# A change to a kernel

A Trainium2 kernel in raw Bass. Each change is traced through the code before it is run; then its result is given, and at the end why.

## The inputs

From the reference program:

~~~python
kernel_name = 'mk_sandwich_d2_jaxref_r4_b7c72c'
~~~

The reference program's inputs, by name, type and shape:

~~~text
L0_attn_x: float32 [8, 512, 512]
L0_ffn_factors: float32 [8, 512, 512]
L0_ffn_bias: float32 [512]
L1_attn_norm_scale: float32 [512]
L1_attn_split_scale: float32 [512]
L1_attn_Wq: float32 [512, 512]
L1_attn_Wk: float32 [128, 512]
L1_attn_Wv: float32 [128, 512]
L1_attn_Wo: float32 [512, 512]
L1_ffn_gate_w: float32 [1408, 512]
L1_ffn_up_w: float32 [1408, 512]
L1_ffn_down_w: float32 [512, 1408]
L1_ffn_gate_s: float32 [1408]
L1_ffn_up_s: float32 [1408]
L1_ffn_down_s: float32 [512]
~~~

## The kernel

This version passes the check below. Parts that the changes do not touch are left out, as marked.

~~~python
from contextlib import ExitStack
import concourse.bass as bass
from concourse import mybir
P = 128
B = 8
N = 512
T = N // P
HEADS = 8
GROUPS = 2
DH = 64
HPG = HEADS // GROUPS
INTER = 1408
IT = INTER // P
# ... lines 14 to 27 left out
def rows_of(dram, b):
    if isinstance(b, int):
        return dram[b, :, :].rearrange("(t p) n -> p t n", p=P)
    return dram[bass.ds(b, 1), :, :].rearrange("a (t p) n -> p (a t) n", p=P)
# ... lines 32 to 35 left out
        last = nc.tensor.matmul(out, lhsT, rhs, start=(n == 0), stop=(n == len(pairs) - 1))
# ... lines 37 to 67 left out
class FirstNorm:
    def __init__(self, nc, s, stack, name):
        def sb(what, shape):
            return stack.enter_context(nc.sbuf_tensor(f"{name}_{what}", shape, F32, side="right"))
        def sem(what):
            return s.stack.enter_context(nc.semaphore(f"{name}_{what}"))
        self.bn, self.mv = sb("bn", [P, T, 6]), sb("mv", [P, T, 2])
        self.ve, self.rs, self.shift = sb("ve", [P, T]), sb("rs", [P, T]), sb("shift", [P, T])
        self.own_bn, self.stats = sem("own_bn"), sem("stats")
        self.pool_step, self.scales = sem("pool_step"), sem("scales")
# ... lines 78 to 89 left out
def attention_and_map(nc, s, resident, x_in, xt_in, factors, bias, x_out, attention_buffers, following):
    if True:
        def sb(name, shape, dt=F32):
            return resident.enter_context(nc.sbuf_tensor(name, shape, dt))
        def sem(name):
            return s.stack.enter_context(nc.semaphore("a0_" + name))
        s.x = sb("x_resident", [P, B * T, N])
        s.factor_sum = sb("factor_sum", [P, T, N])
        x_scaled = sb("x_scaled", [P, T, N])
# ... lines 99 to 109 left out
        rs = sb("rs", [P, T])
# ... lines 111 to 137 left out
        context = [s.banks.enter_context(nc.psum_tensor(f"context{i}", [P, N], F32)) for i in range(T)]
# ... lines 139 to 143 left out
        first_stats, first_scaled = sem("first_stats"), sem("first_scaled")
        pool_step, scales = sem("pool_step"), sem("scales")
        scaled_ready, xh_ready, xl_ready = sem("scaled_ready"), sem("xh_ready"), sem("xl_ready")
# ... lines 147 to 157 left out
        def map_sem(name):
            return s.stack.enter_context(nc.semaphore("f0_" + name))
# ... lines 160 to 167 left out
        m_normed, m_added = map_sem("normed"), map_sem("added")
        stored = [map_sem(f"stored{b}") for b in range(B)]
# ... lines 170 to 173 left out
        g, rest = s.g, s.first_map
        def block_at(t):
            return slice(t * P, (t + 1) * P)
        block = s.block
        @block.sync
        def _(sp):
            def load_x(b):
                sp.dma_start(s.x[:, b * T:(b + 1) * T, :], rows_of(x_in, b)).then_inc(x_loaded, 16)
            def load_half(b, h):
                if b > 0:
                    sp.wait_ge(xtl_ready, (b - 1) * T + 2 * h + 2)
                sp.dma_start(xt[:, 2 * h:2 * h + 2, :],
                             rows_of(xt_in, b)[:, 2 * h:2 * h + 2, :]).then_inc(xt_loaded[h], 16)
            for t in range(T):
                sp.dma_start(s.x[:, t, :], rows_of(x_in, 0)[:, t, :]).then_inc(first_x_loaded[t], 16)
            for b in range(B):
# ... lines 190 to 197 left out
                if b == 0:
                    sp.dma_start(s.factor_sum[:, :, :], rows_of(factors, 0)).then_inc(factor_loaded, 16)
            sp.dma_start(bias_rows[:, :], bias.partition_broadcast(P)).then_inc(bias_loaded, 16)
            sp.wait_ge(ctx_ready, B * T)
# ... lines 202 to 210 stand in the diff
                        fetch_piece(s, sp, n)
# ... lines 212 to 221 stand in the diff
                half = slice(2 * h, 2 * h + 2)
                pool.wait_ge(first_stats, h + 1)
                nc.gpsimd.tensor_scalar(raw_eps[:, 0, half], mv[:, half, 1], EPS, EPS, ALU.add, ALU.mult)
                row_scales(nc, s, pool, mv[:, half, :], ve[:, half], rs[:, half], shift[:, half],
                           s.minus_half[:, half], pool_step, h * 2).then_inc(first_scaled if h == 0 else scales, 1)
            def scales_of(b):
                pool.wait_ge(stats, b)
                nc.gpsimd.tensor_scalar(raw_eps[:, b % T, :], mv[:, :, 1], EPS, EPS, ALU.add, ALU.mult)
# ... lines 230 to 242 stand in the diff
                pool.wait_ge(inv_ready, b * T + t + 1)
                nc.gpsimd.tensor_scalar(prob[:, t, :], prob[:, t, :], inv_sum[:, p * T + t:p * T + t + 1],
                                        1.0, ALU.mult, ALU.mult).then_inc(prob_ready, 1)
            def output_scales(b, h):
                half = slice(2 * h, 2 * h + 2)
                pool.wait_ge(ostats, b * 2 + h + 1)
                nc.gpsimd.tensor_tensor(ove[:, half], omv[:, half, 1], raw_eps[:, b % T, half], ALU.add)
                nc.gpsimd.tensor_scalar(oshift[:, half], omv[:, half, 0], -1.0, None, ALU.mult).then_inc(opool, 1)
                pool.wait_ge(opool, b * 4 + h * 2 + 1)
                nc.gpsimd.tensor_tensor(ors[:, half], ove[:, half], s.minus_half[:, half], ALU.pow).then_inc(opool, 1)
                pool.wait_ge(opool, b * 4 + h * 2 + 2)
                nc.gpsimd.tensor_tensor(oshift[:, half], oshift[:, half], ors[:, half], ALU.mult).then_inc(oscales, 1)
# ... lines 255 to 275 left out
            def map_add(b, t):
                pool.wait_ge(m_normed, b * T + t + 1)
                x = s.x[:, b * T + t, :]
# ... lines 279 to 285 stand in the diff
                if b >= 2:
                    output_scales(b - 2, 1)
# ... lines 288 to 292 left out
                if first:
                    scaled_x(1, (0,))
# ... lines 295 to 346 left out
        def _(act):
# ... lines 348 to 356 left out
            def copy_upper(b, t):
                act.wait_ge(scored, b * T + t + 1)
                nc.scalar.copy(upper[t][:, :], score[t % 2][:, (t + 1) * P:]).then_inc(copied, 1)
# ... lines 360 to 393 left out
            def map_hi(b, p, t):
                act.wait_ge(m_turn_ready, b * T + t + 1)
                if t == 0 and b == 1:
                    act.wait_ge(ctx_ready, (B - 1) * T)
                if t == 0 and b >= 2:
                    act.wait_ge(mix_ready, (b - 1) * T)
                nc.scalar.copy(m_xth[p][:, :, block_at(t)], blocks_of(m_turned[t % 2][:, :])).then_inc(m_hi_ready, 1)
            def map_norm(b, t):
# ... lines 402 to 405 left out
                else:
                    act.wait_ge(m_added, (b - 1) * T + t + 1)
# ... lines 408 to 410 left out
                hi_of_xn(0, 0, t)
            def body(b, p, first, last):
# ... lines 413 to 421 stand in the diff
                if b >= 2:
                    norm(b - 2, 2)
                exp(b, p, 0)
                copy_upper(b, 1)
# ... lines 426 to 430 left out
                copy_upper(b, 2)
# ... lines 432 to 455 left out
                elif not first:
# ... lines 457 to 462 left out
                if last:
# ... lines 464 to 473 stand in the diff
            norm(B - 1, 1)
# ... lines 475 to 477 left out
            def query_weights_hi(k):
                if k == 0:
                    act.wait_ge(g.features_ready, 2)
                    act.wait_ge(stored[0], 16)
                nc.scalar.activation(g.wqh[:, k, :], s.prob[:, k, :], ACT.Identity,
                                     scale=s.feature[:, 3, k:k + 1]).then_inc(g.wq_hi, 1)
            def key_value_weights_hi(k):
                if k == 0:
                    act.wait_ge(stored[2], 16)
# ... lines 487 to 504 left out
        def _(dve):
# ... lines 506 to 525 left out
            def lo_of_xn(b, p, t):
                dve.wait_ge(scaled_ready, b * T + t + 1)
                dve.wait_ge(xh_ready, b * T + t + 1)
                nc.vector.scalar_tensor_tensor(out=xl[p][:, t, :], in0=x_scaled[:, t, :], scalar=shift[:, t:t + 1],
                                               in1=xh[p][:, t, :].bitcast(F32), op0=ALU.add,
                                               op1=ALU.subtract).then_inc(xl_ready, 1)
# ... lines 532 to 541 left out
            def inverse(b, p, t):
                dve.wait_ge(exp_ready, b * T + t + 1)
                nc.vector.reciprocal(inv_sum[:, p * T + t:p * T + t + 1],
                                     row_sum[:, p * T + t:p * T + t + 1]).then_inc(inv_ready, 1)
# ... lines 546 to 582 left out
            def mixed_of(b, t):
# ... lines 584 to 588 left out
                nc.vector.scalar_tensor_tensor(out=mixed[:, t, :], in0=mix[t][:, :], scalar=RANK ** -0.5,
                                               in1=bias_rows[:, :], op0=ALU.mult, op1=ALU.add).then_inc(mixed_ready, 1)
# ... lines 591 to 601 left out
                last.then_inc(m_ostats, 1)
            for h in range(2):
# ... lines 604 to 611 stand in the diff
                if last:
                    map_tile_stats(0, 0)
# ... lines 614 to 640 left out
                if last:
                    dve.wait_ge(weights, 1)
                    nc.vector.tensor_tensor(ml[:, :, :], s.factor_sum[:, :, :], mh[:, :, :].bitcast(F32),
                                            ALU.subtract).then_inc(weights, 1)
                else:
                    lo_of_xn(b + 1, 1 - p, 0)
                inverse(b, p, 2)
                if not last:
                    lo_of_xn(b + 1, 1 - p, 1)
                if not first:
                    output_stats(b - 1, 1)
                lo_of_prob(b, p, 0)
                if first:
# ... lines 654 to 668 stand in the diff
                    output_stats(b - 1, 2)
                lo_of_xt(b, p, 2)
# ... lines 671 to 756 left out
                map_body(b, b % 2)
            rest.mixed_of, rest.tile_output_stats, rest.output_stats = mixed_of, map_tile_output_stats, map_output_stats
# ... lines 759 to 767 stand in the diff
                    pe.wait_ge(copied, b * (T - 1) + t)
                for r in range(t):
# ... lines 770 to 777 stand in the diff
                                               stop=(k == T - 1 and r is xl))
                own.then_inc(scored, 1)
            def turn(b, p, g, first):
# ... lines 781 to 783 left out
                for k in range(T):
                    last = nc.tensor.transpose(turned[g % 2][:, block_at(k)], prob[:, g, block_at(k)], s.identity[:, :])
# ... lines 786 to 816 left out
            def map_turn(b, p, t):
# ... lines 818 to 822 left out
                for k in range(T):
                    last = nc.tensor.transpose(m_turned[t % 2][:, block_at(k)], m_xn[p][:, t, block_at(k)],
                                               s.identity[:, :])
                last.then_inc(m_turn_ready, 1)
            def mixes(b, p, t):
# ... lines 828 to 833 left out
                if b > 0:
                    pe.wait_ge(mixed_ready, (b - 1) * T + t + 1)
# ... lines 836 to 841 stand in the diff
            contexts(B - 1, (B - 1) % 2, 0)
            map_turn(0, 0, 2)
# ... lines 844 to 852 left out
def prepare(nc, s):
    s.identity = s.stack.enter_context(nc.sbuf_tensor("identity", [P, P], F32))
# ... lines 855 to 859 left out
    with nc.Block() as block:
        @block.gpsimd
        def _(pool):
# ... lines 863 to 865 left out
            nc.gpsimd.memset(s.identity[:, :], 0.0).then_inc(zeroed, 1)
# ... lines 867 to 879 left out
STATS = (17, 18, 21, 22)
SCALES = (31, 0)
# ... lines 882 to 888 stand in the diff
BY_MAP = sum(MAP_PIECES) + LAST_MAP_PIECES
assert BY_MAP + sum(len(steps) for steps in STEP_PIECES) == PIECES
# ... lines 891 to 897 left out
def side_schedule():
    shares, end = [], {}
    waiting = [(name, 1 if name[0] == "h" or name == "v" else 3 * T) for name in NAMES]
    at = room = 0
    for u in range(UNITS):
        shares.append([])
        room = min(room, 0) + (SHARE_BESIDE_OUT if (u - OUT_LAG) % T < 2 else SHARE if u < 6 * T else SHARE_AT_END)
        while waiting and room >= 0.5:
# ... lines 906 to 913 left out
            step = min(count - at, max(1, int(room / cost + 0.5)))
# ... lines 915 to 936 left out
def side_use(b, name):
    if isinstance(b, int) and b <= 0:
        return AHEAD + b * len(SPLIT) + SPLIT.index(name)
    j = NAMES.index(name)
    if isinstance(b, int) and b >= B - 1 and name[0] == "w":
        missing = [n for n in NAMES[:j] if n in SPLIT and (b == B or n not in IN_LAST)]
        j -= len(missing) + (len(SPLIT) - len(IN_LAST) if b == B else 0)
    return b * len(NAMES) + (AHEAD - T + j)
def side_split(b, name):
    return b * len(SPLIT) + (AHEAD + SPLIT.index(name) + 1)
# ... lines 947 to 954 left out
    return not drain and (not last or name in IN_LAST)
# ... lines 956 to 971 left out
def attention_fetch(nc, s, stack, norm_scale, split_scale, wq_t, wk_t, wv_t, wo_t, x_in):
    def sb(name, shape):
        return stack.enter_context(nc.sbuf_tensor("g_" + name, shape, F32, side="right"))
    s.prob = sb("prob", [P, T, N])
    s.total = sb("total", [P, T, N])
    s.out_sum = sb("out_sum", [P, T, N])
# ... lines 978 to 980 left out
    s.piece_read, s.lo_step, s.lo_turned = [
        s.stack.enter_context(nc.semaphore("f1_" + name)) for name in ("piece_read", "lo_step", "lo_turned")]
# ... lines 983 to 994 left out
def attention_tensors(nc, s, stack):
    def sb(name, shape, dt=F32):
        return stack.enter_context(nc.sbuf_tensor("g_" + name, shape, dt))
# ... lines 998 to 1004 left out
    g.oh, g.ol = sb("oh", [P, T, N], F32R), sb("ol", [P, T, N], F32R)
    g.h, g.xn = sb("h", [P, 2, N]), sb("xn", [P, 2, N])
    g.kh, g.kl = sb("kh", [P, 2, GROUPS, N], F32R), sb("kl", [P, 2, GROUPS, N], F32R)
# ... lines 1008 to 1022 left out
    def sem(name):
        return s.stack.enter_context(nc.semaphore("a1_" + name))
# ... lines 1025 to 1028 left out
def grouped_attention(nc, s, x_in, x_out, gated, norm_in):
    if True:
        def sem(name):
            return s.stack.enter_context(nc.semaphore("a1_" + name))
        own, rest = s.g, s.first_map
        wqh, wql, wkh, wkl, wvh, wvl = own.wqh, own.wql, own.wkh, own.wkl, own.wvh, own.wvl
        woh, wol, hth, htl, res, h, q = own.woh, own.wol, own.hth, own.htl, own.res, own.h, own.q
        kh, kl, v, pth, ptl, oh, ol = own.kh, own.kl, own.v, own.pth, own.ptl, own.oh, own.ol
        v_lo_part, xn, v_turned = own.v_lo_part, own.xn, own.v_turned
        x, prob, total, out_sum, feature = s.x_pair, s.prob, s.total, s.out_sum, s.feature
# ... lines 1039 to 1047 left out
        res_loaded, stored = sem("res_loaded"), sem("stored")
        s.attended_stored = stored
        own_bn, stats, pool_step, scales = norm_in.own_bn, norm_in.stats, sem("pool_step"), sem("scales")
        h_ready, kept_ready, exponents_set = sem("h_ready"), sem("kept_ready"), sem("exponents_set")
        side_ready, side_hi, side_free = sem("side_ready"), sem("side_hi"), sem("side_free")
# ... lines 1053 to 1056 left out
        oh_ready, ol_ready, k_repeated = sem("oh_ready"), sem("ol_ready"), sem("k_repeated")
# ... lines 1058 to 1067 left out
        def _(sp):
            def store(b):
                if isinstance(b, int) and b == B - 1:
                    sp.wait_ge(last_added, T)
                else:
                    sp.wait_ge(added, (b + 2) * T)
                sp.dma_start(rows_of(x_out, b), res[:, :, :]).then_inc(stored, 16)
            def body(b, p, first, last):
                def load_x(b, p):
                    sp.wait_ge(s.mixed_stored[b], 16)
                    sp.dma_start(x[:, p, :, :], rows_of(x_in, b)).then_inc(x_loaded[p], 16)
                if first:
# ... lines 1080 to 1085 stand in the diff
                    load_x(b + 2, p)
                else:
                    sp.wait_ge(h_ready, (b + 1) * T)
# ... lines 1089 to 1095 stand in the diff
                        sp.wait_ge(s.mixed_stored[5], 16)
                    sp.dma_start(res[:, :, :], rows_of(x_in, b - 1)).then_inc(res_loaded, 16)
                if last:
                    sp.wait_ge(s.lo_step, 1)
                    sp.dma_start(lo_row, s.lo_column).then_inc(s.lo_turned, 16)
                    sp.wait_ge(side_ready, side_use(b, "q3") + 1)
# ... lines 1102 to 1104 left out
                else:
                    n, end = first_piece(b), first_piece(b + 1)
                    sp.wait_ge(side_ready, side_use(b, "h3") + 1)
# ... lines 1108 to 1111 left out
                        sp.wait_ge(s.piece_read, at - 1)
                        fetch_piece(s, sp, at)
# ... lines 1114 to 1121 stand in the diff
            sp.sem_inc(stored, 16)
            written_out(body)
            sp.wait_ge(scored, B * UNITS)
            gated.load_weights(sp, 2)
            sp.wait_ge(stored, B * 16)
            sp.dma_start(res[:, :, :], rows_of(x_in, B - 1)).then_inc(res_loaded, 16)
# ... lines 1128 to 1132 left out
            sp.wait_ge(side_ready, side_use(B, "wo3") + 1)
# ... lines 1134 to 1139 left out
            sp.wait_ge(stored, (B + 1) * 16)
# ... lines 1141 to 1143 left out
        def _(pool):
# ... lines 1145 to 1188 left out
            def lo_of_output(b, m):
                pool.wait_ge(oh_ready, b * T + m + 1)
                if b == 0 and m == 0:
                    pool.wait_ge(s.mixed_stored[B - 1], 16)
                nc.gpsimd.tensor_tensor(ol[:, m, :], out_sum[:, m, :], oh[:, m, :].bitcast(F32),
                                        ALU.subtract).then_inc(ol_ready, 1)
# ... lines 1195 to 1201 left out
            def output_scales(b, i):
                half = slice(2 * i, 2 * i + 2)
# ... lines 1204 to 1224 left out
            def step(b, p, u, first, last, drain):
                if u > 0 or not first:
                    if not drain or u == 0:
                        normalise(b * UNITS + u - 1, u + 3)
                if first and u - 1 in LAST_MAP:
                    rest.add(B - 1, LAST_MAP.index(u - 1))
                if first and u - 1 in OUTPUT_WEIGHTS:
                    output_weights_lo(OUTPUT_WEIGHTS.index(u - 1))
                for m, at in enumerate(CONVERT):
                    if at + 1 == u and not drain:
                        lo_of_output(b, m)
                    if at + 1 - UNITS == u and not first:
                        lo_of_output(b - 1, m)
                if u in RESIDUAL and not first:
                    residual(b - 1, 1 - p, RESIDUAL.index(u))
                for i in range(2):
                    if u == WO[2 * i + 1] + 2 and not first:
                        output_scales(b - 1, i)
                if u in ADD and not first and not drain:
                    add(b - 1, ADD.index(u))
                if not last and not drain:
                    if first and u in FIRST_SCALES:
                        scales_of(1, 1, FIRST_SCALES.index(u))
                    if u == WO[-1] + 3:
                        keep_scales(b + 1, 1 - p)
                    if u == SCALES[0]:
                        scales_of(b + 2, p, 0)
                    if u == SCALES[1] and not first:
                        scales_of(b + 1, 1 - p, 1)
            def body(b, p, first, last):
                for u in range(UNITS):
                    step(b, p, u, first, last, False)
# ... lines 1257 to 1263 stand in the diff
            gated.lo_of_hidden(pool, 0, 0, 0)
            gated.lo_of_hidden(pool, 0, 0, 1)
# ... lines 1266 to 1271 left out
        def _(act):
            def h_of(b, p, t):
                if t == 0:
                    act.wait_ge(scales, b + 1)
# ... lines 1276 to 1340 left out
            def step(b, p, u, first, last, drain):
                g = b * UNITS + u
                turn_u = u - TURN_LAG
                if not (first and turn_u < 0) and not (drain and turn_u >= 0):
                    if turn_u % T == 0 and not (first and turn_u < 2 * T):
                        act.wait_ge(out_ready, b * HEADS + turn_u // T - 1)
                    act.wait_ge(turn_ready, g - TURN_LAG + 1)
                    at = turn_u % T
                    nc.scalar.copy(pth[:, (turn_u // T) % 2, :, at * P:(at + 1) * P],
                                   blocks_of(turned[(g - TURN_LAG) % 3][:, :])).then_inc(hi_ready, 1)
                for name in side_done(u, first, last, drain, 1):
                    if name in SPLIT and name not in BEHIND_EXP:
                        hi_of(b, p, name)
                if not drain:
                    exp(g, u, first)
                for name, lag in BEHIND_EXP.items():
                    if END[name] + lag == u and side_runs(name, first, last, drain):
                        hi_of(b, p, name)
                if first and u in LAST_MAP:
                    rest.norm(B - 1, LAST_MAP.index(u))
                if first and u in OUTPUT_WEIGHTS:
                    output_weights_hi(OUTPUT_WEIGHTS.index(u))
                done = u - OUT_LAG - 1
                if done % T == 0 and not (first and done < 0) and not (drain and done >= 0):
                    v_lo_of(b * HEADS + done // T, done // T)
                if u in NORM and not first:
                    norm(b - 1, NORM.index(u))
                if u in H and not drain:
                    h_of(b + 1, 1 - p, H.index(u))
                if last and not drain and u in HIGH_WEIGHTS:
                    gated.high_part(act, HIGH_WEIGHTS.index(u) // 3, HIGH_WEIGHTS.index(u) % 3)
            def body(b, p, first, last):
                for u in range(UNITS):
# ... lines 1374 to 1385 stand in the diff
            gated.silu_of(act, 0, 0, 2, True)
            gated.high_tile(act, 3)
# ... lines 1388 to 1396 left out
        def _(dve):
# ... lines 1398 to 1414 left out
            def lo_of(b, p, name, part=None):
# ... lines 1416 to 1421 left out
                if name[0] == "h":
                    cols = slice(int(name[1]) * P, (int(name[1]) + 1) * P)
# ... lines 1424 to 1501 left out
            def step(b, p, u, first, last, drain):
# ... lines 1503 to 1523 left out
                if not (first and turn_u < 0) and not (drain and turn_u >= 0):
                    dve.wait_ge(hi_ready, g - TURN_LAG + 1)
                    cols = slice(turn_u % T * P, (turn_u % T + 1) * P)
# ... lines 1527 to 1553 left out
            def body(b, p, first, last):
                for u in range(UNITS):
                    step(b, p, u, first, last, False)
# ... lines 1557 to 1560 left out
            def last_total(t):
                total_of(B - 1, side_use(B, f"wo{t}"), t)
# ... lines 1563 to 1575 stand in the diff
            gated.low_tile(dve, 3)
            last_total(2)
# ... lines 1578 to 1588 left out
        def _(pe):
            def side_bank(use):
                if not (isinstance(use, int) and use < 2):
                    pe.wait_ge(side_free, use - 1)
            def turn_h(b, use, t):
                side_bank(use)
                pe.wait_ge(h_ready, b * T + t + 1)
                for k in range(T):
                    cols = slice(k * P, (k + 1) * P)
                    last = nc.tensor.transpose(side[use % 2][:, cols], h[:, t % 2, cols], s.identity[:, :])
                last.then_inc(side_ready, 1)
            def turn_v(b, use):
                side_bank(use)
                pe.wait_ge(side_hi, side_split(b - 1, "vt"))
                for t in range(T):
                    cols = slice(t * P, (t + 1) * P)
# ... lines 1605 to 1608 left out
            def side_share(b, name, start, end, done):
# ... lines 1610 to 1623 left out
                for m in range(start, end):
                    k, n = m // 3, m % 3
                    if name in ("k", "vt"):
                        wh, wl = (wkh, wkl) if name == "k" else (wvh, wvl)
                        pairs = split(wh[:, k, :], wl[:, k, :], hth[:, k, :], htl[:, k, :])
                    else:
                        cols = slice(int(name[-1]) * P, (int(name[-1]) + 1) * P)
# ... lines 1631 to 1655 left out
            def step(b, p, u, first, last, drain, between=None):
                g = b * UNITS + u
                turn_u = u - TURN_LAG
                if not (first and turn_u < 0) and not (drain and turn_u >= 0):
                    pe.wait_ge(prob_ready, g - TURN_LAG + 1)
                    if first and turn_u < 3:
                        pe.wait_ge(rest.mixed_ready, (B - 1) * T + (1, 2, 4)[turn_u])
                    else:
                        pe.wait_ge(lo_ready, g - TURN_LAG - 2)
                    for k in range(T):
                        cols = slice(k * P, (k + 1) * P)
                        mm = nc.tensor.transpose(turned[(g - TURN_LAG) % 3][:, cols], prob[:, turn_u % 4, cols],
                                                 s.identity[:, :])
                    mm.then_inc(turn_ready, 1)
                if not drain:
                    hd, row = u // T, u % T
                    if u == 0:
                        pe.wait_ge(side_free, side_use(b - 1, "q0") + 1)
                        pe.wait_ge(k_repeated, (b + 1) * 64)
                    elif u % (2 * T) == 0:
                        pe.wait_ge(side_free, side_use(b, f"q{u // (2 * T)}") + 1)
                    if not (first and u < 2):
                        pe.wait_ge(exp_ready, g - 1)
                    lhsT = q[:, hd, row * P:(row + 1) * P]
                    products(nc, score[u % 2][:, :], [(lhsT, kh[:, p, hd // HPG, :]), (lhsT, kl[:, p, hd // HPG, :])]
                             ).then_inc(scored, 1)
                if between is not None:
                    between()
                out_u = u - OUT_LAG
                if out_u % T < 2 and not (first and out_u < 0) and not (drain and out_u >= 0):
                    hd = out_u // T
                    if out_u % T == 0:
                        pe.wait_ge(lo_ready, (b * HEADS + hd + 1) * T)
                        if not (first and hd == 0):
                            pe.wait_ge(sum_ready, b * HEADS + hd)
                    for t in (out_u % T * 2, out_u % T * 2 + 1):
                        lhsT = v[:, p if out_u >= 0 else 1 - p, t, hd % HEADS // HPG, :]
                        nc.tensor.matmul(output[:, :], lhsT, pth[:, hd % 2, t, :],
                                         start=(t == 0), stop=False)
                        mm = nc.tensor.matmul(output[:, :], lhsT, ptl[:, hd % 2, t, :], start=False,
                                              stop=(t == T - 1))
                    if t == T - 1:
                        mm.then_inc(out_ready, 1)
                if not drain:
                    for name, start, end, done in side_works(u, first, last, drain):
                        side_share(b, name, start, end, done)
# ... lines 1702 to 1704 left out
            def last_steps(with_lo):
                halves = (range(0, 2), range(2, 4))
                for u in range(INNER_FROM, UNITS):
                    step(B - 1, (B - 1) % 2, u, False, True, False)
                    if u == INNER_FROM:
                        pe.wait_ge(side_free, side_use(B, "wo0") - 1)
                        gated.weights_of(pe, 0, with_lo)
                    if u == INNER_FROM + 2:
                        pe.wait_ge(side_free, side_use(B, "wo0"))
                    if u < INNER_FROM + 4:
                        gated.inner_part(pe, 0, 0, (u - INNER_FROM) // 2, halves[(u - INNER_FROM) % 2], with_lo)
                def second_gate():
                    gated.weights_of(pe, 1, with_lo)
                    pe.wait_ge(exp_ready, B * UNITS - 1)
                    gated.inner_part(pe, 0, 1, 0, range(T), with_lo)
# ... lines 1720 to 1729 stand in the diff
                gated.inner_of(pe, 0, 0, 2, with_lo)
                for t in range(T):
                    side_share(B, f"wo{t}", 0, 3 * T, True)
                gated.weights_of(pe, 3, with_lo)
                gated.inner_of(pe, 0, 0, 3, with_lo)
                gated.down_of(pe, 0, 0, 0, with_lo, (
                    (sum_ready, B * HEADS), (lo_ready, B * UNITS),
                    (side_free, side_use(B, "wo2") + 1), (side_free, side_use(B, "wo3") + 1)))
                gated.down_of(pe, 0, 0, 1, with_lo)
                gated.pe_rest(pe, with_lo)
# ... lines 1740 to 1756 left out
class Gated:
    def __init__(self, nc, s, stack, weights, gate_s, up_s, down_s, x_in, out, norm_in):
# ... lines 1759 to 1761 left out
        def sem(name):
            return s.stack.enter_context(nc.semaphore("f1_" + name))
# ... lines 1764 to 1767 left out
        self.hidden, self.hh, self.hl, self.silu, self.y = own.hidden, own.hh, own.hl, own.silu, own.y
# ... lines 1769 to 1773 left out
        first = side_use(B - 1, "wo2") % 2
        self.inner = [s.side[first], s.side[1 - first], s.score[0], s.score[1]]
        self.down = [s.output[0], s.output[1], s.turned[0], s.turned[1]]
        self.bn, self.mv, self.ve, self.rs, self.shift = norm_in.bn, norm_in.mv, norm_in.ve, norm_in.rs, norm_in.shift
        self.own_bn, self.stats, self.pool_step, self.scales = (
            norm_in.own_bn, norm_in.stats, norm_in.pool_step, norm_in.scales)
        self.raw_loaded = [sem(f"raw_loaded{i}") for i in range(4)]
        self.x_loaded = [sem(f"x_loaded{p}") for p in range(2)]
        self.scale_loaded, self.wh_ready, self.wl_ready, self.stored = (
            sem("scale_loaded"), sem("wh_ready"), sem("wl_ready"), sem("stored"))
# ... lines 1784 to 1787 left out
        self.hh_ready, self.hl_ready, self.down_used = sem("hh_ready"), sem("hl_ready"), sem("down_used")
# ... lines 1789 to 1791 left out
        self.last_down, self.scaled_sum = sem("last_down"), sem("scaled_sum")
        self.last_shifted = sem("last_shifted")
    def tensors(self, nc, stack, prefix, kind):
        def sb(name, shape, dt=F32):
            return stack.enter_context(nc.sbuf_tensor(prefix + name, shape, dt))
# ... lines 1797 to 1804 left out
        own.xn_first, own.hidden, own.xn_second = sb("xn_first", [P, 2, N]), sb("hidden", [P, 2, N]), sb("xn_second", [P, 2, N])
        own.hh, own.hl = sb("hh", [P, 2, N], F32R), sb("hl", [P, 2, N], F32R)
# ... lines 1807 to 1850 left out
    def lo_of_hidden(self, pool, b, p, i):
        at = (i + p) % 2
        pool.wait_ge(self.hh_ready, b * IT + i + 1)
        self.nc.gpsimd.tensor_tensor(self.hl[:, at, :], self.hidden[:, at, :], self.hh[:, at, :].bitcast(F32),
                                     ALU.subtract).then_inc(self.hl_ready, 1)
    def scales_of(self, pool, b):
        pool.wait_ge(self.xn_ready, b * T)
        wait_alone(pool, self.s, self.stats, b + 1)
        row_scales(self.nc, self.s, pool, self.mv, self.ve[:, :], self.rs[:, :], self.shift[:, :],
                   self.s.minus_half[:, :], self.pool_step, b * 2).then_inc(self.scales, 1)
# ... lines 1861 to 1868 left out
    def pool_rest(self, pool):
        for i in range(2, IT):
            self.lo_of_hidden(pool, 0, 0, i)
            if i == 9:
                self.scales_of(pool, 1)
        def body(b, p, last):
            for i in range(IT):
                if i == 1:
                    self.output_scales(pool, b - 1)
                if 2 <= i < 2 + T:
# ... lines 1879 to 1885 stand in the diff
            pool.wait_ge(self.ostats, B + half)
            row_scales(self.nc, self.s, pool, self.omv[:, at, :], self.ove[:, at], self.ors[:, at], self.oshift[:, at],
                       self.s.minus_half[:, at], self.opool, (B - 1 + half) * 2).then_inc(self.oscales, 1)
# ... lines 1889 to 1898 left out
    def silu_of(self, act, b, p, i, first):
        act.wait_ge(self.gate_ready, b * IT + i + 1)
        if not (first and i < 2):
            act.wait_ge(self.hidden_ready, b * IT + i - 1)
# ... lines 1903 to 1964 left out
        at = (i + p) % 2
# ... lines 1966 to 1969 left out
        at = (i + p) % 2
# ... lines 1971 to 1985 left out
    def lo_of_xt(self, dve, b, p, t):
        dve.wait_ge(self.th_ready, b * T + t + 1)
        cols = slice(t * P, (t + 1) * P)
        self.nc.vector.tensor_tensor(self.xtl[:, :, cols], blocks_of(self.inner[turn_bank(p, t)][:, :]),
                                     self.xth[:, :, cols].bitcast(F32), ALU.subtract).then_inc(self.tl_ready, 1)
    def y_of(self, dve, b, t, last=False):
# ... lines 1992 to 2009 left out
    def dve_rest(self, dve):
# ... lines 2011 to 2018 left out
        def body(b, p, last):
            for i in range(IT):
                if i == 0:
                    for t in range(T):
# ... lines 2023 to 2028 stand in the diff
                    self.stats_of(dve, b + 1, 1 - p)
# ... lines 2030 to 2033 left out
        for half in range(2):
            self.y_of(dve, B - 1, 2 * half, True)
            self.y_of(dve, B - 1, 2 * half + 1, True)
            self.tile_output_stats(dve, B - 1, 2 * half)
            self.tile_output_stats(dve, B - 1, 2 * half + 1).then_inc(self.own_obn, 1)
            dve.wait_ge(self.own_obn, B + half)
# ... lines 2040 to 2055 left out
    def turn(self, pe, b, p, t):
        pe.wait_ge(self.xn_ready, b * T + t + 1)
        pe.wait_ge(self.hidden_ready, b * IT - 1 + t // 2)
        for k in range(T):
            cols = slice(k * P, (k + 1) * P)
# ... lines 2061 to 2063 left out
    def inner_part(self, pe, p, i, j, blocks, with_lo):
        w = self.w[i]
        for k in blocks:
            cols = slice(k * P, (k + 1) * P)
            pairs = [(w[:, 0, j, cols], self.xth[:, k, :]), (w[:, 0, j, cols], self.xtl[:, k, :])]
            if with_lo:
                pairs.append((w[:, 1, j, cols], self.xth[:, k, :]))
            for n, (lhsT, rhs) in enumerate(pairs):
                last = self.nc.tensor.matmul(self.inner[pair_at(p, i) + j][:, :], lhsT, rhs,
                                             start=(k == 0 and n == 0), stop=(k == T - 1 and n == len(pairs) - 1))
        if k == T - 1:
            last.then_inc((self.gate_ready, self.up_ready)[j], 1)
    def weights_of(self, pe, i, with_lo):
        pe.wait_ge(self.wl_ready if with_lo else self.wh_ready, parts_done(i))
    def inner_of(self, pe, b, p, i, with_lo):
        if i == 0:
            pe.wait_ge(self.tl_ready, (b + 1) * T)
        if i >= 2:
            pe.wait_ge(self.hidden_ready, b * IT + i - 1)
        for j in range(2):
            self.inner_part(pe, p, i, j, range(T), with_lo)
    def down_of(self, pe, b, p, i, with_lo, bank_free=None):
        pe.wait_ge(self.hl_ready, b * IT + i + 1)
        if i == 0 and bank_free is None:
            pe.wait_ge(self.y_ready, b * T)
        at = (i + p) % 2
        for t in range(T):
            if bank_free is not None:
                pe.wait_ge(*bank_free[t])
            cols = slice(t * P, (t + 1) * P)
            hh, hl, wh, wl = self.hh[:, at, cols], self.hl[:, at, cols], self.w[i][:, 0, 2, :], self.w[i][:, 1, 2, :]
            halves = ((hh, wh), (hl, wh), (hh, wl)) if with_lo else ((hh, wh), (hl, wh))
            for n, (l, r) in enumerate(halves):
                last = self.nc.tensor.matmul(self.down[t][:, :], l, r, start=(i == 0 and n == 0),
# ... lines 2098 to 2117 stand in the diff
            self.inner_of(pe, 0, 0, i, with_lo)
            self.down_of(pe, 0, 0, i - 2, with_lo)
        self.down_of(pe, 0, 0, IT - 2, with_lo)
        for t in range(T):
            self.turn(pe, 1, 1, t)
        self.down_of(pe, 0, 0, IT - 1, with_lo)
        def body(b, p, last):
            for i in range(IT):
                self.inner_of(pe, b, p, i, with_lo)
                if last and i == IT - 1:
# ... lines 2128 to 2137 left out
def four_blocks(nc, x_in, xt_in, factors, bias, norm_scale, split_scale, wq_t, wk_t, wv_t, wo_t,
# ... lines 2139 to 2141 left out
    with ExitStack() as stack:
# ... lines 2143 to 2147 left out
        with ExitStack() as tensors, ExitStack() as started, ExitStack() as banks, nc.Block() as s.block:
            s.banks = banks
            def attention_buffers():
# ... lines 2151 to 2154 left out
                s.x_pair = stack.enter_context(nc.sbuf_tensor("x_pair", [P, 2, T, N], F32, side="right"))
# ... lines 2156 to 2189 left out
~~~

## The check

Each version is built for the chip and then run in the instruction-level simulator with its race detector on. The run must end, and the outputs must be finite and agree with the reference within bounds. A version can fail by a data race, a semaphore race, a deadlock, NaN or inf, wrong values, a read of memory that it has not written, or a refusal by the build. The simulator fills memory that was never written with NaN and refuses most reads of bytes that still belong to an earlier tile. The race detector takes semaphore waits and drains, with what follows from them, as order. Queue order serves between TensorE's matmuls and transposes, except in the row-tile case below; on another engine it does not order a compute instruction's write after an earlier compute instruction's read, whatever the distance. It also counts as data races, when nothing orders them, two engines on one PSUM bank and 32-partition quadrant, reads included; two matmuls from different row tiles of one tiling mode into one bank and quadrant; and two Pool instructions in which different Q7 cores both read or both write the same 16 partitions, the cores being counted from each operand's start partition. A wait on an engine's compute instruction covers its earlier compute instructions. Most reads of SBUF or PSUM bytes last written under another tensor's name are refused, padding included.

## Change 1, to the kernel above

~~~diff
--- before.py
+++ after.py
@@ -202,9 +202,11 @@
             fetch(sp, "start")
             for n in range(T):
                 fetch_piece(s, sp, n)
-            for b in range(B - 1):
+            def store(b):
                 sp.wait_ge(m_added, (b + 1) * T)
                 sp.dma_start(rows_of(x_out, b), s.x[:, b * T:(b + 1) * T, :]).then_inc(stored[b], 16)
+            for b in range(B - 2):
+                store(b)
                 if b == 3:
                     sp.wait_ge(s.piece_read, T)
                     for n in range(T, BY_MAP):
@@ -212,10 +214,7 @@
                 if b == 1:
                     sp.wait_ge(stored[0], 16)
                     fetch(sp, "stored")
-            def store_last():
-                sp.wait_ge(m_added, B * T)
-                sp.dma_start(rows_of(x_out, B - 1), s.x[:, (B - 1) * T:, :]).then_inc(stored[B - 1], 16)
-            rest.store_last = store_last
+            rest.store = store
         @block.gpsimd
         def _(pool):
             def first_scales(h):
@@ -230,13 +229,10 @@
                 row_scales(nc, s, pool, mv, ve[:, :], rs[:, :], shift[:, :], s.minus_half[:, :],
                            pool_step, b * 2 + 2).then_inc(scales, 1)
             def scaled_x(b, tiles):
-                if b == 0:
-                    pool.wait_ge(*((first_scaled, 1) if tiles[0] == 0 else (scales, 1)))
-                elif tiles[0] == 0:
+                if tiles[0] == 0:
                     pool.wait_ge(scales, b + 1)
                 for t in tiles:
-                    if b > 0:
-                        pool.wait_ge(xl_ready, (b - 1) * T + t + 1)
+                    pool.wait_ge(xl_ready, (b - 1) * T + t + 1)
                     nc.gpsimd.tensor_scalar(x_scaled[:, t, :], s.x[:, b * T + t, :], rs[:, t:t + 1], 1.0,
                                             ALU.mult, ALU.mult).then_inc(scaled_ready, 1)
             def probabilities(b, p, t):
@@ -279,7 +275,6 @@
                 nc.gpsimd.tensor_tensor(x, x, normed[:, t, :], ALU.add).then_inc(m_added, 1)
             for h in range(2):
                 first_scales(h)
-                scaled_x(0, (2 * h, 2 * h + 1))
             def body(b, p, first, last):
                 if not last and not first:
                     add_factor(b + 1)
@@ -413,9 +408,12 @@
                 if last:
                     act.wait_ge(factor_summed, (B - 1) * 16)
                     nc.scalar.copy(mh[:, :, :], s.factor_sum[:, :, :]).then_inc(weights, 1)
+                if first:
+                    copy_upper(b, 0)
                 hi_of_xt(b, p, 0)
                 hi_of_xt(b, p, 1)
-                copy_upper(b, 0)
+                if not first:
+                    copy_upper(b, 0)
                 if not first:
                     hi_of_prob(b - 1, 1 - p, 2)
                     hi_of_prob(b - 1, 1 - p, 3)
@@ -464,10 +462,10 @@
                     hi_of_prob(b, p, 2)
                     hi_of_prob(b, p, 3)
             written_out(body)
+            map_hi(0, 0, 0)
+            map_hi(0, 0, 1)
             norm(B - 2, 2)
             norm(B - 2, 3)
-            map_hi(0, 0, 0)
-            map_hi(0, 0, 1)
             map_hi(0, 0, 2)
             map_hi(0, 0, 3)
             norm(B - 1, 0)
@@ -604,8 +602,15 @@
                 tile_stats(0, 2 * h)
                 tile_stats(0, 2 * h + 1)
                 first_stats_of(h)
-            for t in range(T):
-                lo_of_xn(0, 0, t)
+            def first_scaled_x(h):
+                dve.wait_ge(*((first_scaled, 1) if h == 0 else (scales, 1)))
+                for t in (2 * h, 2 * h + 1):
+                    nc.vector.tensor_scalar(x_scaled[:, t, :], s.x[:, t, :], rs[:, t:t + 1], 1.0,
+                                            ALU.mult, ALU.mult).then_inc(scaled_ready, 1)
+            for h in range(2):
+                first_scaled_x(h)
+                lo_of_xn(0, 0, 2 * h)
+                lo_of_xn(0, 0, 2 * h + 1)
             def body(b, p, first, last):
                 if b >= 2:
                     output_stats(b - 2, 3)
@@ -654,15 +659,15 @@
                     lo_of_xn(1, 1, 2)
                 maximum(b, p, 3)
                 lo_of_prob(b, p, 1)
+                if first:
+                    lo_of_xn(1, 1, 3)
+                elif not last:
+                    lo_of_xn(b + 1, 1 - p, 2)
+                inverse(b, p, 3)
                 if last:
                     for t in range(T):
                         map_tile_stats(1, t)
                     map_stats(1)
-                elif first:
-                    lo_of_xn(1, 1, 3)
-                else:
-                    lo_of_xn(b + 1, 1 - p, 2)
-                inverse(b, p, 3)
                 if not last and not first:
                     lo_of_xn(b + 1, 1 - p, 3)
                 if not first:
@@ -759,9 +764,6 @@
         @block.tensor
         def _(pe):
             def scores(b, p, t, first):
-                if t == 0 and not first:
-                    pe.wait_ge(xh_ready, (b + 1) * T)
-                    pe.wait_ge(xl_ready, (b + 1) * T)
                 if not (first and t < 2):
                     pe.wait_ge(exp_ready, b * T + t - 1)
                 if t > 0:
@@ -770,8 +772,8 @@
                     nc.tensor.transpose(score[t % 2][:, block_at(r)], upper[r][:, block_at(t - r - 1)],
                                         s.identity[:, :])
                 for k in range(T):
-                    if first and t == 0:
-                        pe.wait_ge(xl_ready, k + 1)
+                    if t == 0:
+                        pe.wait_ge(xl_ready, b * T + k + 1)
                     for l, r in ((xh, xh), (xl, xh), (xh, xl)):
                         own = nc.tensor.matmul(score[t % 2][:, t * P:], l[p][:, k, block_at(t)], r[p][:, k, t * P:],
                                                start=(k == 0 and l is xh and r is xh),
@@ -836,6 +838,8 @@
                 products(nc, mix[t][:, :],
                          [(l[p][:, k, block_at(t)], r[:, k, :])
                           for k in range(T) for l, r in ((m_xth, mh), (m_xtl, mh), (m_xth, ml))]).then_inc(mix_ready, 1)
+            for i in range(40):
+                nc.tensor.transpose(context[3][:, block_at(i % T)], s.identity[:, :], s.identity[:, :])
             written_out(body)
             map_turn(0, 0, 0)
             map_turn(0, 0, 1)
@@ -882,7 +886,7 @@
 H = (5, 6, 8, 11)
 CONVERT = (25, 26, 32, 39)
 SHARE, SHARE_AT_END, SHARE_BESIDE_OUT = 8, 7, 3
-LAST_MAP = (0, 1, 2, 3)
+LAST_MAP = (1, 2, 3, 4)
 PIECES = 3 * IT
 MAP_PIECES, LAST_MAP_PIECES = (0, 0, 2, 2, 0, 0, 0, 2), 2
 STEP_PIECES = [(20, 26, 28, 30)] * 4 + [(20, 28, 30)] * 3
@@ -1080,6 +1084,7 @@
                     sp.wait_ge(s.piece_read, BY_MAP)
                     load_x(1, 1)
                     repeat_k(-1, 1)
+                    rest.store(B - 2)
                 if b < B - 2:
                     sp.wait_ge(h_ready, (b + 1) * T)
                     sp.wait_ge(x_loaded[p], (b - p) * 8 + 16)
@@ -1089,7 +1094,7 @@
                     sp.wait_ge(stored, (b - B + 4) * 16)
                     gated.load_x(sp, b + 2 - B, p)
                 if first:
-                    rest.store_last()
+                    rest.store(B - 1)
                 if not first:
                     sp.wait_ge(stored, b * 16)
                     if b == 1:
@@ -1114,8 +1119,11 @@
                 if not first:
                     store(b - 1)
             def repeat_k(b, p):
-                sp.wait_ge(side_free, side_use(b, "k") + 1)
                 for part in (kh, kl):
+                    if part is kh:
+                        sp.wait_ge(side_hi, side_split(b, "k"))
+                    else:
+                        sp.wait_ge(side_free, side_use(b, "k") + 1)
                     for g in range(GROUPS):
                         sp.dma_start(part[HALF[1 - g], 1 - p, g, :].bitcast(F32),
                                      part[HALF[g], 1 - p, g, :].bitcast(F32)).then_inc(k_repeated, 16)
@@ -1257,7 +1265,6 @@
             written_out(body)
             step(B, 0, 0, False, True, True)
             lo_of_output(B - 1, 2)
-            lo_of_output(B - 1, 3)
             residual(B - 1, (B - 1) % 2, 0)
             residual(B - 1, (B - 1) % 2, 1)
             pool.wait_ge(out_ready, B * HEADS)
@@ -1374,12 +1381,12 @@
                     step(b, p, u, first, last, False)
             written_out(body)
             step(B, 0, 0, False, True, True)
+            step(B, 0, 1, False, True, True)
+            step(B, 0, 2, False, True, True)
+            step(B, 0, 3, False, True, True)
             act.wait_ge(gated.scale_loaded, 48)
             act.wait_ge(ol_ready, B * T + 2)
             gated.silu_of(act, 0, 0, 0, True)
-            step(B, 0, 1, False, True, True)
-            step(B, 0, 2, False, True, True)
-            step(B, 0, 3, False, True, True)
             gated.silu_of(act, 0, 0, 1, True)
             gated.high_tile(act, 2)
             step(B, 0, 6, False, True, True)
@@ -1563,13 +1570,17 @@
                 total_stats(B - 1, side_use(B, f"wo{t}"), t)
             step(B, 0, 0, False, True, True)
             step(B, 0, 1, False, True, True)
+            step(B, 0, 2, False, True, True)
+            step(B, 0, 3, False, True, True)
             gated.hidden_of(dve, 0, 0, 0, True)
             gated.hi_of_hidden(dve, 0, 0, 0, True)
-            step(B, 0, 2, False, True, True)
-            step(B, 0, 3, False, True, True)
             gated.hidden_of(dve, 0, 0, 1, True)
             gated.hi_of_hidden(dve, 0, 0, 1, True)
             step(B, 0, 7, False, True, True)
+            dve.wait_ge(oh_ready, B * T)
+            dve.wait_ge(ol_ready, B * T + 3)
+            nc.vector.tensor_tensor(ol[:, 3, :], out_sum[:, 3, :], oh[:, 3, :].bitcast(F32),
+                                    ALU.subtract).then_inc(ol_ready, 1)
             gated.low_tile(dve, 2)
             last_total(0)
             last_total(1)
@@ -1720,10 +1731,9 @@
                 step(B, 0, 0, False, True, True, second_gate)
                 step(B, 0, 1, False, True, True)
                 step(B, 0, 2, False, True, True)
+                step(B, 0, 3, False, True, True)
                 pe.wait_ge(exp_ready, B * UNITS)
-                gated.inner_part(pe, 0, 1, 1, halves[0], with_lo)
-                step(B, 0, 3, False, True, True)
-                gated.inner_part(pe, 0, 1, 1, halves[1], with_lo)
+                gated.inner_part(pe, 0, 1, 1, range(T), with_lo)
                 step(B, 0, 5, False, True, True)
                 step(B, 0, 6, False, True, True)
                 gated.weights_of(pe, 2, with_lo)
@@ -1879,7 +1889,8 @@
                     self.add(pool, b - 1, 1 - p, i - 2)
                 if i == 9 and not last:
                     self.scales_of(pool, b + 1)
-                self.lo_of_hidden(pool, b, p, i)
+                if not (last and i == IT - 1):
+                    self.lo_of_hidden(pool, b, p, i)
         self.later_batches(pool, body)
         for half in range(2):
             at = slice(2 * half, 2 * half + 2)
@@ -2023,6 +2034,12 @@
                         self.y_of(dve, b - 1, t)
                 self.hidden_of(dve, b, p, i, False)
                 self.hi_of_hidden(dve, b, p, i, False)
+                if last and i == IT - 1:
+                    at = (i + p) % 2
+                    dve.wait_ge(self.hh_ready, B * IT)
+                    dve.wait_ge(self.hl_ready, B * IT - 1)
+                    self.nc.vector.tensor_tensor(self.hl[:, at, :], self.hidden[:, at, :],
+                                                 self.hh[:, at, :].bitcast(F32), ALU.subtract).then_inc(self.hl_ready, 1)
                 if i == 0:
                     self.output_stats(dve, b - 1)
                 if i == 8 and not last:
@@ -2098,20 +2115,24 @@
                                              stop=(i == IT - 1 and n == len(halves) - 1))
         last.then_inc(self.down_used, 1)
     def last_two_downs(self, pe, b, p, with_lo):
-        for t in range(T):
+        def part(t, i):
+            at = (i + p) % 2
             cols = slice(t * P, (t + 1) * P)
+            hh, hl, wh, wl = self.hh[:, at, cols], self.hl[:, at, cols], self.w[i][:, 0, 2, :], self.w[i][:, 1, 2, :]
+            if t == 0:
+                pe.wait_ge(self.hh_ready, b * IT + i + 1)
+            self.nc.tensor.matmul(self.down[t][:, :], hh, wh, start=False, stop=False)
+            if with_lo:
+                self.nc.tensor.matmul(self.down[t][:, :], hh, wl, start=False, stop=False)
+            if t == 0:
+                pe.wait_ge(self.hl_ready, b * IT + i + 1)
+            last = self.nc.tensor.matmul(self.down[t][:, :], hl, wh, start=False, stop=(i == IT - 1))
+            if i == IT - 1:
+                last.then_inc(self.last_down, 1)
+        for half in ((0, 1), (2, 3)):
             for i in (IT - 2, IT - 1):
-                at = (i + p) % 2
-                hh, hl, wh, wl = self.hh[:, at, cols], self.hl[:, at, cols], self.w[i][:, 0, 2, :], self.w[i][:, 1, 2, :]
-                if t == 0:
-                    pe.wait_ge(self.hh_ready, b * IT + i + 1)
-                self.nc.tensor.matmul(self.down[t][:, :], hh, wh, start=False, stop=False)
-                if with_lo:
-                    self.nc.tensor.matmul(self.down[t][:, :], hh, wl, start=False, stop=False)
-                if t == 0:
-                    pe.wait_ge(self.hl_ready, b * IT + i + 1)
-                last = self.nc.tensor.matmul(self.down[t][:, :], hl, wh, start=False, stop=(i == IT - 1))
-            last.then_inc(self.last_down, 1)
+                for t in half:
+                    part(t, i)
     def pe_rest(self, pe, with_lo):
         for i in range(4, IT):
             self.weights_of(pe, i, with_lo)
~~~

### Trace

1. Hunks in order.
- SP: `store(b)` loops over `range(B - 2)`; batches 6 and 7 go through `rest.store`. Touches `m_added`, `stored[b]`, `s.x`.
- Pool: `scaled_x` loses its b=0 branch and its batch 0 calls. Touches `x_scaled`, `rs`, `scaled_ready`.
- ACT: `copy_upper(0,0)` precedes `hi_of_xt`; `map_hi(0,0,0..1)` precede `norm(B-2,2..3)`.
- DVE: `first_scaled_x`; later, `inverse(b,p,3)` precedes the map statistics of batch 1.
- PE: `scores` waits on `xl_ready` per k; 40 transposes write `context[3]`.
- `LAST_MAP` becomes (1,2,3,4).
- Grouped SP: `rest.store(B - 2)`, `rest.store(B - 1)`; `repeat_k` waits `side_hi` for kh and `side_free` for kl.
- Tail: `ol[:,3]` of the last batch moves from Pool to DVE; drain steps 1..3 are regrouped on ACT, DVE and PE.
- Gated: the last `hl` moves to DVE; `last_two_downs` is reordered.

2. Stores. The loop now runs b=0..5; its special cases b==1 and b==3 stay inside. Batch 6 waits `m_added` 28, batch 7 waits 32. Only Pool's `map_add` increments are printed, so the values rise in order. Could a wait on `stored[6]` stand ahead of this store? Printed waits on the list are [0] and [2] for weights, [0] also ahead of `fetch(sp, "stored")`, [5] for `res`, [B-1] for `ol` at b==0,m==0, and `mixed_stored[b]` in `load_x`. Before `rest.store(6)`, SP loads batch 1 and possibly batch 0. `load_x(6)` comes at b=4. The index pattern suggests `oh` overlays batch 6, whose conversion is around u=25, long after SP needs only m_added 28. No printed line forms a cycle; the writer of `oh` is in left-out lines.

3. `scaled_x` on DVE. h=0 waits `first_scaled` 1, h=1 waits `scales` 1. Pool's `first_scales(1)` waits `first_stats` 2, which DVE has issued in the earlier loop, so nothing blocks. The bytes `s.x[:, t, :]` were already read by DVE's tile statistics. `rs` halves are disjoint columns. DVE's `lo_of_xn` waits `scaled_ready` t+1, which orders the same-engine read after write, and `xh_ready` t+1.

4. Does `scaled_ready`, now incremented by two engines, race? Pool's first increment is `scaled_x(1,(0,))`, after `pool.wait_ge(scales, 2)`. That value needs `scales_of(1)`, which waits `stats` 1. The only initial statistics printed use `first_stats`; batch 1 statistics belong to DVE's body, after both `first_scaled_x` calls. A wait on that instruction covers the earlier DVE ones, so all four DVE increments precede Pool's. The same chain orders Pool's rewrite of `rs` after DVE's reads. For `x_scaled[:,t]`, `xl_ready` t+1 comes after DVE's write and DVE's read. Closed.

5. ACT order. `copy_upper(0,0)` waits `scored` 1; the first score needs xl 1..4, and those need only `hi_of_xn(0,0,t)`, which ACT issues before the body. No `hi_of_xt` is in that chain. `copied` still counts tile 0 first. `map_hi(0,0,0)` waits `m_turn_ready` 1 from `map_turn(0,0,0)`, which PE issues directly after its body and before `contexts(B-1,..,0)`. Could it need `norm(B-2,2)`? It needs `m_xn[0]`, whose writer is left out; the printed PE order has no context call of B-1 ahead of it. No cycle is visible.

6. `scores`. At t=0 the k-th product waits `b*T+k+1`; all four have passed before t=1. The removed `xh_ready` wait is implied, because every `lo_of_xn` waits `xh_ready` for that tile. For b=7 the last value is 32, the total. DVE's `inverse(…,3)` waits only `exp_ready`, so going ahead of the map statistics adds no printed dependency.

7. The 40 transposes read `s.identity`, written in the prepare block, and write fp32 into `context[3]`, SBUF to PSUM, legal for TensorE. They precede every PE product, so any reader of that bank follows a later start group. Here PE writes against PE writes are served by queue order, since all of them use the full 128 rows and so one row tile. The Trainium skill's PSUM page says an fp32 transpose may set the written bits; the context group's start clears them.

8. `LAST_MAP`. ACT runs `norm(7,0)` at u=1, Pool adds at u=2; the last pair is u=4 and u=5. ACT's norm comes after `exp` and waits on no Pool step of a later u. H begins at 5, still after the last norm. Store 7 waits 32 and `ol` at u=26 waits for that store. PE's early turns wait `mixed_ready`, not the norm. Any overlay of the norm buffers by early units is in left-out lines.

9. `repeat_k`. `side_split(-1,"k")` equals AHEAD − len(SPLIT) + index + 1, the same number as `side_use(-1,"k") + 1`. For positive b it is the count `turn_v` uses in its form for "vt". The value marks ACT's high copy of k. kh is read by that DMA, and its destination half was last read by PE scores that precede the k products ACT waited for. DVE's low part only reads kh. kl still waits `side_free`. `k_repeated` gains 64 per batch as before, and PE waits only for full multiples.

10. Last `ol`. `ol_ready` against ACT's `B * T + 2`: CONVERT gives tiles 0 and 1 done inside batch 7 (u=26,27), which would be 30 without extras; 34 implies four earlier counts. After tile 2 the count is 35 = B*T+3, exactly DVE's wait, and its increment gives 36. Does DVE's wait `oh_ready` 32 hang? The printed ACT, Pool and PE steps contain no oh conversion, so it is DVE's; tile 3 falls at 39−32 = 7 and `step(B,0,7)` stands just before the wait. Were it on ACT behind `silu_of(…,2)`, PE's wait for `low_tile(2)` would close a ring; the printed ACT step excludes that within steps. Pool's tile 2 needs only oh 31 from DVE step 0. Closed.

11. Drain. ACT steps 1..3 wait for PE turns; PE reaches step 3 without `silu` or `hidden`. PE's second gate waits `exp_ready` 255 and weights 1, as before. `inner_part(1,1)` still follows `exp_ready` 256, and accumulates k=0..3 whole. DVE's `hidden_of(0)` waits on silu, which now follows steps already fed. No ring.

12. Last `hl`. IT=11, so hh 88 and hl 87. Pool's i=9 produces 87 from DVE's hh 87; DVE then increments to 88. The slot was last read by `down_of` i=8; the earlier Pool write had just the hh chain, and DVE's wait on `hh_ready` 88 carries the same ordering. Pool skips precisely that index.

13. `last_two_downs`. Order is (t0,t1) with i=9, then i=10; then (t2,t3). Waits at t==0 of the first half cover the second. Each bank gets both i, with stop and `last_down` at i=10, in tile order 0..3. Values agree.

14. No fault is established. The riskiest new access is DVE's write of `ol[:, 3, :]`, closed by `dve.wait_ge(ol_ready, B * T + 3)` with the self-produced `oh_ready`; the remaining doubt is the hidden producers around `map_hi` and the overlays near `LAST_MAP`. The forecast is a pass.

Verdict before the run: it passes the check (chance of passing: 84 in 100).

### Result

The version passed the check. It also gave the right result on a Trainium2 chip.

## Why change 1 passed

A near version failed with a semaphore race:

~~~text
SemaphoreRace: DVE (I-10815) increments semaphore 210:f1_hl_ready from 87 to 88 and is not ordered after PE (I-16531)'s wait for it >= 87, which can be met by Pool (I-5638) (incremented it to 87) and also by this update: on hardware the wait may pass after either.
~~~

From that version to this one:

~~~diff
--- before.py
+++ after.py
@@ -1579,4 +1579,5 @@
             step(B, 0, 7, False, True, True)
             dve.wait_ge(oh_ready, B * T)
+            dve.wait_ge(ol_ready, B * T + 3)
             nc.vector.tensor_tensor(ol[:, 3, :], out_sum[:, 3, :], oh[:, 3, :].bitcast(F32),
                                     ALU.subtract).then_inc(ol_ready, 1)
@@ -2037,4 +2038,5 @@
                     at = (i + p) % 2
                     dve.wait_ge(self.hh_ready, B * IT)
+                    dve.wait_ge(self.hl_ready, B * IT - 1)
                     self.nc.vector.tensor_tensor(self.hl[:, at, :], self.hidden[:, at, :],
                                                  self.hh[:, at, :].bitcast(F32), ALU.subtract).then_inc(self.hl_ready, 1)
~~~

Change 1 gives the last `hl_ready` increment to DVE, while Pool still makes those before it. With `IT` = 11 and `B` = 8, Pool's last one (i=9) brings the count to 87, and DVE's brings it to 88. On PE, `part(0, IT - 2)` waits for `b * IT + i + 1` = 87.

In the near version DVE waited only for `hh_ready` 88, which does not show that Pool had finished. DVE's increment could therefore arrive while Pool's was still outstanding and supply the count of 87. PE would then read the i=9 `hl` slot before Pool had written it. The message names exactly this: DVE's update against PE's wait for >= 87, with Pool (I-5638) as the other increment that can meet it.

The line `dve.wait_ge(self.hl_ready, B * IT - 1)` makes DVE wait for 87. Its increment then follows Pool's, and 87 can only mean that Pool is done. The deciding rule, that a wait must not be one that different unordered increments can meet, comes from the message and the check. The version passed the check and gave the right result on the chip. The near version on a chip: not run.

The trace in hindsight. The forecast was right. Step 12 came closest: it recounts 87 and 88 correctly, but relies on `hh_ready` 88 for the slot's reuse and never quotes the `hl_ready` wait or asks whether PE's wait for 87 could be met by DVE's increment. Step 4 did ask that kind of question, for `scaled_ready`. Steps 2, 5, 8 and 10 rested partly on left-out lines: the writer of `oh`, the writer of `m_xn[0]`, the overlays, and the DVE step. The pass settles those doubts for the checker, and the chip run gave right values.

To carry over. When the last increment of a counting semaphore moves to another engine, check that the new increment is ordered after the old engine's last one or after each wait for that count, because such a wait could otherwise be met by the wrong engine.
